# A change to a kernel

A Trainium2 kernel in raw Bass. Each change is traced through the code before it is run; then its result is given, and at the end why.

## The inputs

From the reference program:

~~~python
kernel_name = 'mk_dlrm_tower_d1_rec_r8_9b7a50'
~~~

The reference program's inputs, by name, type and shape:

~~~text
r_bottom_mlp_out: float32 [2048, 128]
ids: int32 [2048, 27]
tbl_0: float32 [1250, 128]
tbl_1: float32 [1250, 128]
tbl_2: float32 [125000, 128]
tbl_3: float32 [1250, 128]
tbl_4: float32 [1000, 128]
tbl_5: float32 [1250, 128]
tbl_6: float32 [12500, 128]
tbl_7: float32 [1000, 128]
tbl_8: float32 [1250, 128]
tbl_9: float32 [1000, 128]
tbl_10: float32 [1250, 128]
tbl_11: float32 [1000, 128]
tbl_12: float32 [1000, 128]
tbl_13: float32 [1250, 128]
tbl_14: float32 [1250, 128]
tbl_15: float32 [1000, 128]
tbl_16: float32 [1250, 128]
tbl_17: float32 [12500, 128]
tbl_18: float32 [12500, 128]
tbl_19: float32 [12500, 128]
tbl_20: float32 [1000, 128]
tbl_21: float32 [1250, 128]
tbl_22: float32 [12500, 128]
tbl_23: float32 [1250, 128]
tbl_24: float32 [1000, 128]
tbl_25: float32 [12500, 128]
tbl_26: float32 [12500, 128]
W_top1: float32 [607, 512]
b_top1: float32 [512]
W_top2: float32 [512, 256]
b_top2: float32 [256]
W_top3: float32 [256, 1]
~~~

## The kernel

This version passes the check below. Parts that the changes do not touch are left out, as marked.

~~~python
from contextlib import ExitStack
import concourse.bass as bass
from concourse import mybir
F32 = mybir.dt.float32
F32R = mybir.dt.float32r
I32 = mybir.dt.int32
U32 = mybir.dt.uint32
ALU = mybir.AluOpType
ACT = mybir.ActivationFunctionType
P = 128
QUADS = 4
QS = P // QUADS
HALF = 2 * P
BANK = 512
BANKS = 5
SELECTED = 10
SPAN = 8
RING = 5
TILE_SLOTS = 2
ID_SLOTS = 10
STAGE_OF = [0, 1, 2, 3, 0, 1, 2, 3, 0, 1]
def table_chunks(rows):
    chunks = -(-rows // P)
# ... lines 24 to 26 left out
def dlrm_tower(nc, bottom, ids, sel_ids, gather_tables, select_tables, w_top1, b_top1, w_top2, b_top2, w_top3, out):
    B, D = bottom.shape
    NGA, NSEL = len(gather_tables), len(select_tables)
    NF = NGA + NSEL
    HALVES = B // HALF
    TILES = 2 * HALVES
    PAIRS = NF * (NF - 1) // 2
    H1, H2 = w_top1.shape[1], w_top2.shape[1]
    M1, M2 = H1 // P, H2 // P
    QN = HALF // QUADS
    assert D == P and w_top1.shape[0] == D + PAIRS + D and NF < QS and M1 == 4 and M2 == 2
    NG = NF - 1
    PAIR_ROWS = [min(P, PAIRS - a) for a in range(0, PAIRS, P)]
    CH = len(PAIR_ROWS)
    X_ORDER = [CH] + list(reversed(range(CH)))
    ONES = PAIR_ROWS[-1]
    X_ROWS = PAIR_ROWS[:-1] + [ONES + 1, D]
    PACKS = []
    for f in range(1, NF):
        k, g = f * (f - 1) // 2, 0
        while g < f:
            n = min(f - g, P - k % P)
            PACKS.append((f, g, n, k // P, k % P))
# ... lines 50 to 59 stand in the diff
    shapes = sorted({t.shape[0] for t in select_tables})
    FOURS = []
    for rows in shapes:
        of_shape = [i for i in range(NSEL) if select_tables[i].shape[0] == rows]
# ... lines 64 to 66 left out
    CHUNKS = [table_chunks(t.shape[0])[1] for t in select_tables]
    CHUNK_AT = [sum(CHUNKS[:i]) for i in range(NSEL)]
    TWOS = [(four[a:a + 2], k, chunks) for four, k, chunks in FOURS for a in range(0, len(four), 2)]
    TWOS = TWOS[:1] + TWOS[-1:] + TWOS[1:-2] + [([i], k, chunks) for four, k, chunks in TWOS[-2:-1] for i in four]
# ... lines 71 to 76 left out
    SETS = [TWOS] + [FOURS] * (HALVES - 1)
    ONEHOTS = [[(j, c) for j, (_, _, chunks) in enumerate(sets) for c in range(chunks)] for sets in SETS]
    OH_AT = [sum(len(one) for one in ONEHOTS[:h]) for h in range(HALVES + 1)]
    ROW_IDS = sorted({c for _, _, c in FOURS})
    ROW_AT = {c: sum(x for x in ROW_IDS if x < c) for c in ROW_IDS}
    GRAMS = P // QUADS // SPAN
    TWO = QUADS // 2
    SIDE = P // 2
    ROWS = SIDE + TWO * NF
    COLS = TWO * NG
    def rows_behind(h, j):
        if h:
            return {len(FOURS) - 2: range(NGR - 1), len(FOURS) - 1: range(NGR - 1, NGR)}.get(j, range(0))
# ... lines 90 to 101 stand in the diff
        claim(*key)
        signal(*key)
    def take_select(h, j):
        for b in range(-(-len(SETS[h][j][0]) // 2)):
            claim("select", h, j, b)
    def take_rows(t, groups=range(NGR)):
# ... lines 108 to 124 stand in the diff
            take_rows(t, [g])
    take_gram(0)
    take_gram(1)
    take_select(1, 0)
    take_rows(2)
    take_select(1, 1)
    take_select(1, 2)
# ... lines 132 to 154 stand in the diff
    out_v = out.rearrange("(m s t b) one -> t m s (b one)", s=QUADS, t=2, b=QS)
    grams = nc.dram_tensor("grams", [TILES, QUADS, NF, NG, QS], F32, kind="Internal").ap()
    with ExitStack() as ctx:
        def sb(name, shape, dt=F32):
            return ctx.enter_context(nc.sbuf_tensor(name, shape, dt))
        def sem(name):
            return ctx.enter_context(nc.semaphore(name))
        ident = sb("ident", [P, P])
# ... lines 163 to 165 left out
        onehot = sb("onehot", [P, RING, 4 * HALF], F32R)
        tab_hi = sb("tab_hi", [P, sum(CHUNKS), D], F32R)
        tab_lo = sb("tab_lo", [P, sum(CHUNKS), D], F32R)
        emb = sb("emb", [P, TILE_SLOTS, NGA, D])
        embT = sb("embT", [P, 2, P, NF])
        inter = sb("inter", [P, COLS, QS])
        misc = sb("misc", [P, (CH + 1) * HALF])
        with nc.sbuf_tensor("raw_hi", [P, M1 + 2, HALF], F32) as raw_hi, nc.sbuf_tensor("raw_lo", [P, M1 + 2, HALF], F32) as raw_lo:
# ... lines 174 to 200 stand in the diff
        row_idf = ctx.enter_context(nc.psum_tensor("row_idf", [P, sum(ROW_IDS)], F32))
        gram = ctx.enter_context(nc.psum_tensor("gram", [P, 2, SPAN, SIDE], F32))
        hi_banks = gram[:, :, :, :].rearrange("p n q c -> p n (q c)")
        ids_loaded = [sem("ids_loaded_first"), sem("ids_loaded_second"), sem("ids_loaded_rest")]
        ids_bc_first = [sem(f"ids_bc_first_{j}") for j in range(len(TWOS))]
        ids_bc_loaded = [sem(f"ids_bc_loaded_{j}") for j in range(len(FOURS))]
        row_id_ready = sem("row_id_ready")
# ... lines 208 to 213 left out
        piece_hi = sem("piece_hi")
        w1_loaded = [sem(f"w1_loaded_{c}") for c in range(CH + 1)]
        w2_loaded = sem("w2_loaded")
        w1_bot_summed = sem("w1_bot_summed")
        w1_hi_ready = sem("w1_hi_ready")
        w1_split = sem("w1_split")
        ones_ready = sem("ones_ready")
# ... lines 221 to 226 stand in the diff
        onehot_used = sem("onehot_used")
        filled = sem("filled")
        freed = [sem(f"freed_{b}") for b in range(BANKS)]
        grammed = sem("grammed")
# ... lines 231 to 236 stand in the diff
        bot_loaded = sem("bot_loaded")
        bottom_hi_ready = sem("bottom_hi_ready")
        y_stored = sem("y_stored")
        block = ctx.enter_context(nc.Block())
        def bank(*key):
            return work[:, use[key][0], :]
        def is_filled(eng, *key):
            eng.wait_ge(filled, fill[key])
        def is_freed(eng, *key):
            eng.wait_ge(freed[use[key][0]], use[key][1] + 1)
        def freeing(*key):
            return freed[use[key][0]]
        def by_tile(*key):
            return bank(*key)[:, 0:HALF].rearrange("d (s t b) -> d t s b", s=QUADS, t=2)
        def load_packs_of_tile(eng, t, packs, loaded):
            at = t % 2 * QUADS
            for f, g, n, c, k in packs:
                eng.dma_start(packed[k:k + n, c, at * QS:(at + QUADS) * QS].rearrange("k (s n) -> k s n", s=QUADS),
                              grams[t, :, f, g:g + n, :].rearrange("s k n -> k s n")).then_inc(loaded[c], 16)
        def store_quads(eng, t, quads):
            for q in quads:
                row, col = q // TWO * SIDE + q % TWO * NF, q % TWO * NG
# ... lines 259 to 265 left out
        def _(sp):
# ... lines 267 to 275 left out
            for n, i in enumerate(TABLE_ORDER):
# ... lines 277 to 284 left out
                k, chunks = table_chunks(select_tables[i].shape[0])
# ... lines 286 to 300 left out
            for j, (four, _, _) in enumerate(FOURS):
                sp.wait_ge(onehot_ready, max(n for n, (two, _) in enumerate(ONEHOTS[0]) if SETS[0][two][0][0] in four) + 1)
                load_ids(1, j)
                if j == 0:
                    load_w1(X_ORDER[CH])
                    sp.dma_start(raw_w2[:, 1, :, :], w_top2.rearrange("(c p) n -> p c n", p=P)).then_inc(w2_loaded, 16)
            sp.wait_ge(table_hi, NSEL)
            sp.wait_ge(table_lo, len(PIECES))
            sp.dma_start(bot[:, :, :], bottom_v[0]).then_inc(bot_loaded, 16)
            for h in range(HALVES):
                if 0 < h < HALVES - 1:
# ... lines 312 to 332 stand in the diff
                    sp.wait_ge(ones_ready, 1)
                if h + 1 < HALVES:
                    load_packs(sp, h, PACKS, packs_loaded)
                else:
                    load_packs_of_tile(sp, 2 * h + 1, SP_PACKS, packs_loaded)
            is_freed(sp, "y", 0)
            sp.dma_start(out_v[0], y_rows[0:HALVES, :].rearrange("m (s b) -> m s b", s=QUADS)).then_inc(y_stored, 16)
            sp.wait_ge(y_stored, 32)
        @block.gpsimd
        def _(pool):
# ... lines 343 to 348 left out
            for t in range(TILES):
# ... lines 350 to 353 left out
                for g, features in enumerate(GROUPS):
                    if t >= TILE_SLOTS:
                        is_filled(pool, "rows", t - TILE_SLOTS, g)
                    for f in features:
                        pool.indirect_dma_start(
                            out=emb[:, t % TILE_SLOTS, f, :], out_offset=None, in_=gather_tables[f],
                            in_offset=bass.IndirectOffsetOnAxis(ap=ids_all[:, t % ID_SLOTS, f:f + 1].bitcast(U32), axis=0),
# ... lines 361 to 367 stand in the diff
        def _(pe):
            def take_bank(*key):
                b, n = use[key]
                if n:
                    pe.wait_ge(freed[b], n)
                return work[:, b, :]
            def select(h, j):
                four, k, chunks = SETS[h][j]
                banks = [take_bank("select", h, j, b) for b in range(-(-len(four) // 2))]
                for c in range(chunks):
                    at = OH_AT[h] + ONEHOTS[h].index((j, c))
                    pe.wait_ge(onehot_ready, at + 1)
                    for i, f in enumerate(four):
                        if h == 0 and c == 0:
                            pe.wait_ge(table_hi, TABLE_ORDER.index(f) + 1)
                        if h == 0 and c % PIECE == 0:
                            pe.wait_ge(table_lo, PIECE_AT[TABLE_ORDER.index(f), c] + 1)
                        out = banks[i // 2][:, i % 2 * HALF:(i % 2 + 1) * HALF]
                        for part in (tab_hi, tab_lo):
                            mm = nc.tensor.matmul(out, part[0:k, CHUNK_AT[f] + c, :], onehot[0:k, at % RING, i * HALF:(i + 1) * HALF],
                                                  start=(c == 0 and i % 2 == 0 and part is tab_hi),
                                                  stop=(c == chunks - 1 and part is tab_lo), skip_group_check=True)
                    mm.then_inc(onehot_used, 1)
            def rows(t, groups):
                for g in groups:
                    features = GROUPS[g]
                    pe.wait_ge(gathered[t % TILE_SLOTS][g], (t // TILE_SLOTS + 1) * 16 * len(features))
                    out = take_bank("rows", t, g)
                    for j, f in enumerate(features):
                        last = nc.tensor.transpose(out[:, j * P:(j + 1) * P], emb[:, t % TILE_SLOTS, f, :], ident[:, :])
                    last.then_inc(filled, 1)
            def products(t, us):
                for b, n in enumerate(upto["gram", t]):
                    pe.wait_ge(freed[b], n)
                for u in us:
                    n = t * GRAMS + u
                    if n >= 2:
                        pe.wait_ge(extracted, n - 1)
                    for q in range(SPAN):
                        a = (u * SPAN + q) * QUADS
                        for side in range(2):
                            two = tile_embT(t)[:, a + side * TWO:a + (side + 1) * TWO, :]
                            last = nc.tensor.matmul(gram[side * SIDE:side * SIDE + TWO * NF, n % 2, q, 0:COLS], two.rearrange("d s f -> d (s f)"),
                                                    two[:, :, 0:NG], start=True, stop=True)
                    last.then_inc(grammed, 1)
            def bottom_rows(h):
                pe.wait_ge(bot_loaded, (h + 1) * 16)
                out = take_bank("bottom", h)
# ... lines 416 to 460 stand in the diff
                select(0, j)
                for t, g in FIRST_ROWS[j]:
                    rows(t, [g])
            products(0, range(GRAMS))
            select(1, 0)
            products(1, range(GRAMS))
            rows(2, range(NGR))
            select(1, 1)
            select(1, 2)
            products(2, range(GRAMS))
# ... lines 471 to 497 stand in the diff
            is_filled(eng, "rows", t, g)
            copy(tile_embT(t)[:, :, f:f + k],
                 bank("rows", t, g)[:, 0:k * P].rearrange("d (f n) -> d n f", n=P)).then_inc(freeing("rows", t, g), 1)
        @block.vector
        def _(dve):
            dve.memset(ident[:, :], 0.0).then_inc(ident_zeroed, 1)
# ... lines 504 to 506 left out
            def split_piece(p):
                n, a, count = PIECES[p]
                i = TABLE_ORDER[n]
                rows = slice(CHUNK_AT[i] + a, CHUNK_AT[i] + a + count)
# ... lines 511 to 513 left out
            def one_hot(h, n):
                j, c = ONEHOTS[h][n]
                four, k, chunks = SETS[h][j]
                at = OH_AT[h] + n
# ... lines 518 to 527 left out
            def sum_w1_bottom():
                dve.wait_ge(w1_loaded[CH], 32)
                nc.vector.tensor_tensor(raw_w1[:, 1, CH, :], raw_w1[:, 1, CH, :], raw_w1[:, 0, CH, :], ALU.add).then_inc(w1_bot_summed, 1)
            def split_w1(c):
                k = X_ROWS[c]
                dve.wait_ge(w1_hi_ready, X_ORDER.index(c) + 1)
                nc.vector.tensor_tensor(w1_lo[0:k, c, :], raw_w1[0:k, 1, c, :], w1_hi[0:k, c, :].bitcast(F32), ALU.subtract).then_inc(w1_split, 1)
            def split_w2():
# ... lines 536 to 571 stand in the diff
                    for i in SETS[0][j][0]:
                        split_piece(PIECE_AT[TABLE_ORDER.index(i), c // PIECE * PIECE])
            for n in range(len(ONEHOTS[1])):
                if n == RING:
                    sum_w1_bottom()
                if n == 8 + RING:
# ... lines 578 to 580 left out
                    dve.wait_ge(table_hi, NSEL)
                    dve.memset(packed[ONES // QS * QS:ONES + 1, CH - 1, :], 1.0).then_inc(ones_ready, 1)
                one_hot(1, n)
            split_bottom(0)
# ... lines 585 to 605 stand in the diff
                n, a, count = PIECES[p]
                act.wait_ge(table_staged[STAGE_OF[n]], 32 * STAGE_OF[:n + 1].count(STAGE_OF[n]))
                if p >= 2:
                    act.wait_ge(table_lo, p - 1)
                nc.scalar.copy(hi_banks[0:K, p % 2, 0:count * D].bitcast(F32R), stage[STAGE_OF[n]][0:K, a * D:(a + count) * D]).then_inc(piece_hi, 1)
            def round_table(n):
                i = TABLE_ORDER[n]
                rows = slice(CHUNK_AT[i], CHUNK_AT[i] + CHUNKS[i])
                nc.scalar.copy(tab_hi[0:K, rows, :].rearrange("p c d -> p (c d)"), stage[STAGE_OF[n]][0:K, 0:CHUNKS[i] * D]).then_inc(table_hi, 1)
            def round_first(j):
                for p in PIECES_OF[j][:2]:
                    round_piece(p)
                round_table(PIECES[PIECES_OF[j][0]][0])
            def round_others(j):
                if len(TWOS[j][0]) > 1:
# ... lines 621 to 630 stand in the diff
                    act.wait_ge(w1_bot_summed, 1)
                else:
                    act.wait_ge(w1_loaded[c], 32 if c == CH - 1 else 16)
                nc.scalar.copy(w1_hi[0:k, c, :], raw_w1[0:k, 1, c, :]).then_inc(w1_hi_ready, 1)
            def round_w2():
                act.wait_ge(w2_loaded, 16)
                nc.scalar.copy(w2_hi[:, :, :].rearrange("p c n -> p (c n)"), raw_w2[:, 1, :, :].rearrange("p c n -> p (c n)")).then_inc(w2_hi_ready, 1)
            def select_out(h, j):
                four, k, chunks = SETS[h][j]
                act.wait_ge(onehot_used, OH_AT[h] + max(x for x, one in enumerate(ONEHOTS[h]) if one[0] == j) + 1)
                for b in range(-(-len(four) // 2)):
                    two = four[2 * b:2 * b + 2]
                    f, n = NGA + two[0], len(two)
                    chosen = bank("select", h, j, b)[:, 0:n * HALF].rearrange("d (f i p) -> d i p f", f=n, p=P)
                    if h == 1:
                        nc.scalar.copy(tile_embT(2)[:, :, f:f + n], chosen[:, 0, :, :])
                        nc.scalar.copy(tile_embT(3)[:, :, f:f + n], chosen[:, 1, :, :]).then_inc(freeing("select", h, j, b), 1)
                    else:
                        nc.scalar.copy(embT[:, :, :, f:f + n], chosen).then_inc(freeing("select", h, j, b), 1)
            def extract(t, u):
                n = t * GRAMS + u
                act.wait_ge(grammed, n + 1)
                if t:
                    act.wait_ge(stored, 16 * QUADS * t)
                nc.scalar.copy(inter[0:ROWS, :, u * SPAN:(u + 1) * SPAN],
# ... lines 656 to 662 stand in the diff
                    k = X_ROWS[c]
                    act.wait_ge(packs_loaded[c], 16 * PACKS_OF[c] * (h + 1))
# ... lines 665 to 687 stand in the diff
            def rows_all(t):
                for g in range(NGR):
                    rows_out(act, nc.scalar.copy, t, g)
            def extract_all(t):
                for u in range(GRAMS):
                    extract(t, u)
            round_first(0)
            round_others(0)
            round_first(1)
            for j in range(len(TWOS)):
                if j + 1 < len(TWOS):
                    round_others(j + 1)
# ... lines 700 to 707 stand in the diff
            for c in X_ORDER:
                round_w1(c)
            round_w2()
# ... lines 711 to 714 left out
            select_out(1, 2)
            extract_all(2)
            round_bottom(0)
# ... lines 718 to 751 stand in the diff
            act.dma_start(out_v[1], y_rows[HALVES:, :].rearrange("m (s b) -> m s b", s=QUADS)).then_inc(y_stored, 16)
NF = 27
D = 128
def kernel(**inputs):
# ... lines 756 to 761 left out
    def take(name, a):
        a = _np.ascontiguousarray(a)
        arrays[f"in_{name}"] = a
        return nc.dram_tensor(f"in_{name}", a.shape, _mybir.dt.from_np(a.dtype), kind="ExternalInput").ap()
# ... lines 766 to 768 left out
    order = gathered + selected
    w = _np.asarray(inputs["W_top1"])
    pairs = [(max(order[f], order[g]), min(order[f], order[g])) for f in range(NF) for g in range(f)]
    at = [D + a * (a - 1) // 2 + b for a, b in pairs]
# ... lines 773 to 785 left out
~~~

## The check

Each version is built for the chip and then run in the instruction-level simulator with its race detector on. The run must end, and the outputs must be finite and agree with the reference within bounds. A version can fail by a data race, a semaphore race, a deadlock, NaN or inf, wrong values, a read of memory that it has not written, or a refusal by the build. The simulator fills memory that was never written with NaN and refuses most reads of bytes that still belong to an earlier tile.

## Change 1, to the kernel above

~~~diff
--- before.py
+++ after.py
@@ -50,10 +50,11 @@
             k, g = k + n, g + n
     PACKS.sort(key=lambda pack: -pack[3])
     PACKS_OF = [len([pack for pack in PACKS if pack[3] == c]) for c in range(CH)]
-    POOL_PACKS = PACKS[5::6]
+    POOL_PACKS = PACKS[2::5]
     SP_PACKS, ACT_PACKS = [[pack for pack in PACKS if pack not in POOL_PACKS][n::2] for n in range(2)]
-    EARLY_PACKS = [PACKS[n::2] for n in range(2)]
-    POOL_PACKS_OF, EARLY_POOL_OF = [[len([pack for pack in packs if pack[3] == c]) for c in range(CH)] for packs in (POOL_PACKS, EARLY_PACKS[1])]
+    EARLY_POOL, EARLY_ACT = PACKS[1::4], PACKS[3::7]
+    EARLY_SP = [pack for pack in PACKS if pack not in EARLY_POOL + EARLY_ACT]
+    POOL_PACKS_OF, EARLY_POOL_OF = [[len([pack for pack in packs if pack[3] == c]) for c in range(CH)] for packs in (POOL_PACKS, EARLY_POOL)]
     assert CH == 3
     NGR = -(-NGA // 4)
     GROUPS = [list(range(g * NGA // NGR, (g + 1) * NGA // NGR)) for g in range(NGR)]
@@ -90,12 +91,16 @@
         return range(0)
     FIRST_ROWS = [[], [(0, 0)], [(0, 1), (0, 2)], [(0, 3), (0, 4)], [(1, 0), (1, 1)], [(1, 2), (1, 3), (1, 4)]]
     assert len(TWOS) == len(FIRST_ROWS) and NGR == 5 and len(FOURS) == 3 and HALVES > 3
+    TAIL = TILES - 3
+    LAST_ROWS = [range(0, 2), range(2, NGR - 1), range(NGR - 1, NGR)]
     SET_START = [four[0] for four, _, _ in TWOS]
-    use, fill, used, upto = {}, {}, [0] * BANKS, {}
+    use, fill, used, upto, embedded = {}, {}, [0] * BANKS, {}, [0] * BANKS
     def claim(*key):
         n = use["next"] = use.get("next", -1) + 1
         use[key] = (n % BANKS, used[n % BANKS])
         used[n % BANKS] += 1
+        if key[0] in ("select", "rows"):
+            embedded[n % BANKS] = used[n % BANKS]
     def signal(*key):
         fill[key] = len(fill) + 1
     def take(*key):
@@ -108,17 +113,7 @@
         for g in groups:
             take("rows", t, g)
     def take_gram(t):
-        upto["gram", t] = list(used)
-    def take_mlp(h, *layers):
-        for layer in layers:
-            for m in range({"mlp1": 2, "mlp2": M2, "mlp3": 1}[layer]):
-                take(layer, h, m)
-    def claim_mlp1(h):
-        for m in range(2):
-            claim("mlp1", h, m)
-    def signal_mlp1(h):
-        for m in range(2):
-            signal("mlp1", h, m)
+        upto["gram", t] = list(embedded)
     for j in range(len(TWOS)):
         take_select(0, j)
         for t, g in FIRST_ROWS[j]:
@@ -132,23 +127,48 @@
     take_gram(2)
     take("bottom", 0)
     take_rows(3)
+    take("mlp1", 0)
+    take("mlp1", 1)
+    take("turn", 0)
     take_gram(3)
-    take_mlp(0, "mlp1")
-    take("bottom", 1)
+    take("mlp2", 0)
     for h in range(2, HALVES):
-        for j in range(len(SETS[h])):
-            take_select(h, j)
-            take_rows(2 * h, rows_behind(h, j))
-        take("bottom", h)
+        b, a, last = 2 * h - 3, 2 * h - 2, h + 1 == HALVES
+        take_select(h, 0)
+        take_select(h, 1)
+        take_rows(2 * h, rows_behind(h, 1))
+        take("turn", b)
+        take_select(h, 2)
+        take_rows(2 * h, rows_behind(h, 2))
+        take("mlp2", b)
+        take("bottom", h - 1)
         take_gram(2 * h)
-        take_mlp(h - 2, "mlp2", "mlp3")
-        take_rows(2 * h + 1)
-        take_gram(2 * h + 1)
-        take_mlp(h - 1, "mlp1")
-    claim_mlp1(HALVES - 1)
-    take_mlp(HALVES - 2, "mlp2", "mlp3")
-    signal_mlp1(HALVES - 1)
-    take_mlp(HALVES - 1, "mlp2", "mlp3")
+        if last:
+            take("mlp1", a)
+            take("bottom", h)
+            take_rows(2 * h + 1, LAST_ROWS[0])
+            take("turn", a)
+            take_rows(2 * h + 1, LAST_ROWS[1])
+            take("mlp2", a)
+            take_rows(2 * h + 1, LAST_ROWS[2])
+            take_gram(2 * h + 1)
+        else:
+            take_rows(2 * h + 1)
+            take("mlp1", a)
+            take("mlp1", a + 1)
+            take("turn", a)
+            take_gram(2 * h + 1)
+            take("mlp2", a)
+    take("mlp1", TILES - 3)
+    take("turn", TILES - 3)
+    take("mlp1", TILES - 2)
+    take("mlp2", TILES - 3)
+    claim("mlp1", TILES - 1)
+    take("turn", TILES - 2)
+    take("mlp2", TILES - 2)
+    signal("mlp1", TILES - 1)
+    take("turn", TILES - 1)
+    take("mlp2", TILES - 1)
     take("y", 0)
     ids_v = ids.rearrange("(n p) f -> p n f", p=P)
     bottom_v = bottom.rearrange("(m b p) d -> m p b d", b=HALF // P, p=P)
@@ -174,27 +194,38 @@
             pass
         with nc.sbuf_tensor("embT_third", [P, P, NF], F32) as embT_third:
             pass
-        with (nc.sbuf_tensor("raw_x", [P, 2, M1 + 2, HALF], F32), nc.sbuf_tensor("raw_h2", [P, M2, HALF], F32), nc.sbuf_tensor("raw_w1", [P, 2, CH + 1, H1], F32) as raw_w1,
+        with (nc.sbuf_tensor("raw_x", [P, 2, M1 + 2, HALF], F32), nc.sbuf_tensor("raw_bc", [P, 2, H2], F32), nc.sbuf_tensor("raw_w1", [P, 2, CH + 1, H1], F32) as raw_w1,
               nc.sbuf_tensor("raw_w2", [P, 2, M1, H2], F32) as raw_w2):
             pass
         x_hi = sb("x_hi", [P, M1 + 2, HALF], F32R)
         x_lo = sb("x_lo", [P, M1 + 2, HALF], F32R)
-        h2 = sb("h2", [P, M2, HALF])
+        b2_bc = sb("b2_bc", [P, H2])
+        w3_bc = sb("w3_bc", [P, H2])
         w1_hi = sb("w1_hi", [P, CH + 1, H1], F32R)
         w1_lo = sb("w1_lo", [P, CH + 1, H1], F32R)
         w2_hi = sb("w2_hi", [P, M1, H2], F32R)
         w2_lo = sb("w2_lo", [P, M1, H2], F32R)
-        small = sb("small", [P, 2 * M2])
-        w3, b2 = small[:, 0:M2], small[:, M2:2 * M2]
-        assert P * NF <= 2 * (M1 + 2) * HALF + M2 * HALF
+        assert P * NF <= 2 * (M1 + 2) * HALF + 2 * H2
         y = row_id[:, 0:TILES].bitcast(F32)
         y_rows = misc[0:TILES, CH * HALF:CH * HALF + P]
         packed = misc[:, 0:CH * HALF].rearrange("p (c n) -> p c n", c=CH)
         bot = misc[:, CH * HALF:(CH + 1) * HALF].rearrange("p (b d) -> p b d", d=D)
-        PAIRS_AT, ODD_AT, H1_AT = 2, M1 + 1, [3, 4, 1, 2]
+        BOTTOM_AT, PAIRS_AT, H1_AT = 0, 1, M1
         stage = [misc, inter[:, :, :].rearrange("p c n -> p (c n)")] + [raw[:, 1:, :].rearrange("p c n -> p (c n)") for raw in (raw_hi, raw_lo)]
         assert max(CHUNKS) * D <= min(COLS * QS, (M1 + 1) * HALF) and D * (HALF // P) == HALF and CH == 3 and len(TABLE_ORDER) == len(STAGE_OF)
         assert all(CHUNKS[i] * D <= (CH + 1) * HALF for n, i in enumerate(TABLE_ORDER) if STAGE_OF[n] == 0)
+        def h1_raw(t):
+            return emb[:, 0, (t - TAIL) * M1:(t - TAIL + 1) * M1, :].rearrange("p c d -> p (c d)") if t >= TAIL else raw_hi[:, H1_AT:, :].rearrange("p c n -> p (c n)")
+        def h1_hi(t):
+            return onehot[:, t - TAIL, 0:H1] if t >= TAIL else x_hi[:, H1_AT:, :].rearrange("p c n -> p (c n)")
+        def h1_lo(t):
+            return onehot[:, t - TAIL, H1:2 * H1] if t >= TAIL else x_lo[:, H1_AT:, :].rearrange("p c n -> p (c n)")
+        def scaled(t):
+            return emb[:, 0, 3 * M1 + (t - TAIL - 1) * M2:3 * M1 + (t - TAIL) * M2, :].rearrange("p c d -> p (c d)") if t > TAIL else raw_lo[:, H1_AT, :]
+        def bottom_hi(h):
+            return onehot[:, RING - 1, 0:HALF] if h + 1 == HALVES else x_hi[:, BOTTOM_AT, :]
+        def bottom_lo(h):
+            return onehot[:, RING - 1, HALF:2 * HALF] if h + 1 == HALVES else x_lo[:, BOTTOM_AT, :]
         def tile_embT(t):
             return embT_third if t == 2 else embT[:, 0 if t == 3 else t % 2, :, :]
         work = ctx.enter_context(nc.psum_tensor("work", [P, BANKS, BANK], F32))
@@ -221,6 +252,7 @@
         w2_hi_ready = sem("w2_hi_ready")
         w2_split = sem("w2_split")
         h1_hi_ready = sem("h1_hi_ready")
+        y_ready = sem("y_ready")
         weights_loaded = sem("weights_loaded")
         gathered = [[sem(f"gathered_{t}_{g}") for g in range(NGR)] for t in range(TILE_SLOTS)]
         onehot_ready = sem("onehot_ready")
@@ -231,6 +263,7 @@
         extracted = sem("extracted")
         stored = sem("stored")
         packs_loaded = [sem(f"packs_loaded_{c}") for c in range(CH)]
+        packs_early = [sem(f"packs_early_{c}") for c in range(CH)]
         packs_pool = [sem(f"packs_pool_{c}") for c in range(CH)]
         packed_hi_ready = sem("packed_hi_ready")
         packed_split = sem("packed_split")
@@ -312,21 +345,20 @@
                     sp.wait_ge(onehot_ready, OH_AT[h + 1])
                     for j in range(len(FOURS)):
                         load_ids(h + 1, j)
+                if h:
+                    is_filled(sp, "bottom", h - 1)
+                    sp.dma_start(bot[:, :, :], bottom_v[h]).then_inc(bot_loaded, 16)
                 store(2 * h)
                 if 2 * h + 2 == TILES - ID_SLOTS:
                     is_filled(sp, "rows", 2 * h + 1, NGR - 1)
                     sp.dma_start(ids_all[:, 0:2 * h + 2, :], ids_v[:, ID_SLOTS:, :]).then_inc(ids_loaded[2], 16)
-                if 0 < h < HALVES - 1:
-                    n = h if h > 1 else 0
-                    is_filled(sp, "bottom", n)
-                    sp.dma_start(bot[:, :, :], bottom_v[n + 1]).then_inc(bot_loaded, 16)
+                if h == 1:
+                    for row, wide in ((b_top2, b2_bc), (w_top3.rearrange("n one -> (n one)"), w3_bc)):
+                        sp.dma_start(wide[:, :], row.rearrange("(o n) -> o n", o=1).to_broadcast([P, H2])).then_inc(weights_loaded, 16)
                 if h + 1 == HALVES:
                     sp.wait_ge(packed_split, CH * h)
-                    load_packs_of_tile(sp, 2 * h, EARLY_PACKS[0], packs_loaded)
+                    load_packs_of_tile(sp, 2 * h, EARLY_SP, packs_early)
                 store(2 * h + 1)
-                if h == 1:
-                    is_filled(sp, "bottom", 1)
-                    sp.dma_start(bot[:, :, :], bottom_v[2]).then_inc(bot_loaded, 16)
                 if 0 < h < HALVES - 1:
                     sp.wait_ge(packed_split, CH * h)
                 elif h == 0:
@@ -361,7 +393,7 @@
                         ).then_inc(gathered[t % TILE_SLOTS][g], 16)
             pool.wait_ge(packed_split, CH * (HALVES - 1))
             pool.wait_ge(stored, 16 * QUADS * (TILES - 1))
-            load_packs_of_tile(pool, TILES - 2, EARLY_PACKS[1], packs_pool)
+            load_packs_of_tile(pool, TILES - 2, EARLY_POOL, packs_pool)
             pool.wait_ge(stored, 16 * QUADS * TILES)
             load_packs_of_tile(pool, TILES - 1, POOL_PACKS, packs_pool)
         @block.tensor
@@ -416,45 +448,40 @@
                 for b in range(HALF // P):
                     last = nc.tensor.transpose(out[:, b * P:(b + 1) * P], bot[:, b, :], ident[:, :])
                 last.then_inc(filled, 1)
-            def mlp1(h, chunks=X_ORDER):
-                if h == 0:
+            def mlp1(t, chunks=X_ORDER):
+                h, side = t // 2, slice(t % 2 * P, (t % 2 + 1) * P)
+                if t == 0:
                     pe.wait_ge(w1_split, CH + 1)
-                blocks = [(take_bank if X_ORDER[0] in chunks else bank)("mlp1", h, m // 2)[:, m % 2 * HALF:(m % 2 + 1) * HALF] for m in range(M1)]
+                out = (take_bank if X_ORDER[0] in chunks else bank)("mlp1", t)
                 for c in chunks:
-                    n = X_ORDER.index(c)
-                    k, at = X_ROWS[c], h % 2 * ODD_AT if c == CH else PAIRS_AT + c
+                    n, k = X_ORDER.index(c), X_ROWS[c]
                     if c == CH:
                         is_freed(pe, "bottom", h)
+                        hi, lo = bottom_hi(h)[:, side], bottom_lo(h)[:, side]
                     else:
-                        pe.wait_ge(packed_split, h * CH + n)
-                    for m, out in enumerate(blocks):
-                        cols = slice(m * P, (m + 1) * P)
-                        nc.tensor.matmul(out, w1_hi[0:k, c, cols], x_hi[0:k, at, :], start=(n == 0 and m % 2 == 0), stop=False, skip_group_check=True)
-                        nc.tensor.matmul(out, w1_hi[0:k, c, cols], x_lo[0:k, at, :], start=False, stop=False, skip_group_check=True)
-                        last = nc.tensor.matmul(out, w1_lo[0:k, c, cols], x_hi[0:k, at, :], start=False, stop=(n == CH), skip_group_check=True)
-                        if n == CH and m % 2:
-                            last.then_inc(filled, 1)
-            def mlp2(h):
-                if h == 0:
-                    pe.wait_ge(weights_loaded, 16 * 2)
+                        pe.wait_ge(packed_split, h * CH + n if h + 1 < HALVES else (h + t % 2) * CH + n)
+                        hi, lo = x_hi[0:k, PAIRS_AT + c, side], x_lo[0:k, PAIRS_AT + c, side]
+                    nc.tensor.matmul(out, hi, w1_hi[0:k, c, :], start=(n == 0), stop=False, skip_group_check=True)
+                    nc.tensor.matmul(out, hi, w1_lo[0:k, c, :], start=False, stop=False, skip_group_check=True)
+                    last = nc.tensor.matmul(out, lo, w1_hi[0:k, c, :], start=False, stop=(n == CH), skip_group_check=True)
+                if X_ORDER[-1] in chunks:
+                    last.then_inc(filled, 1)
+            def turn(t):
+                is_freed(pe, "mlp1", t)
+                out = take_bank("turn", t)
+                for c in range(M1):
+                    last = nc.tensor.transpose(out[:, c * P:(c + 1) * P], h1_raw(t)[:, c * P:(c + 1) * P], ident[:, :])
+                last.then_inc(filled, 1)
+            def mlp2(t):
+                if t == 0:
                     pe.wait_ge(w2_split, 1)
-                for m in range(M2):
-                    out = take_bank("mlp2", h, m)[:, 0:HALF]
-                    for c in range(M1):
-                        if m == 0:
-                            is_freed(pe, "mlp1", h, c // 2)
-                        cols, at = slice(m * P, (m + 1) * P), H1_AT[c]
-                        nc.tensor.matmul(out, w2_hi[:, c, cols], x_hi[:, at, :], start=(c == 0), stop=False)
-                        nc.tensor.matmul(out, w2_hi[:, c, cols], x_lo[:, at, :], start=False, stop=False)
-                        last = nc.tensor.matmul(out, w2_lo[:, c, cols], x_hi[:, at, :], start=False, stop=(c == M1 - 1))
-                    last.then_inc(filled, 1)
-            def mlp3(h):
-                out = take_bank("mlp3", h, 0)
-                for c in range(M2):
-                    is_freed(pe, "mlp2", h, c)
-                    for t in range(HALF // P):
-                        last = nc.tensor.matmul(out[:, t:t + 1], h2[:, c, t * P:(t + 1) * P], w3[:, c:c + 1],
-                                                start=(c == 0 and t == 0), stop=(c == M2 - 1), skip_group_check=True)
+                out = take_bank("mlp2", t)[:, 0:H2]
+                is_freed(pe, "turn", t)
+                for c in range(M1):
+                    hi, lo = h1_hi(t)[:, c * P:(c + 1) * P], h1_lo(t)[:, c * P:(c + 1) * P]
+                    nc.tensor.matmul(out, hi, w2_hi[:, c, :], start=(c == 0), stop=False)
+                    nc.tensor.matmul(out, hi, w2_lo[:, c, :], start=False, stop=False)
+                    last = nc.tensor.matmul(out, lo, w2_hi[:, c, :], start=False, stop=(c == M1 - 1))
                 last.then_inc(filled, 1)
             pe.wait_ge(ident_ready, 1)
             for j in range(len(TWOS)):
@@ -471,27 +498,49 @@
             bottom_rows(0)
             rows(3, range(NGR))
             mlp1(0)
+            mlp1(1)
+            turn(0)
             products(3, range(GRAMS))
-            bottom_rows(1)
+            mlp2(0)
             for h in range(2, HALVES):
-                for j in range(len(FOURS)):
-                    select(h, j)
-                    rows(2 * h, rows_behind(h, j))
-                bottom_rows(h)
-                mlp2(h - 2)
+                b, a = 2 * h - 3, 2 * h - 2
+                select(h, 0)
+                select(h, 1)
+                rows(2 * h, rows_behind(h, 1))
+                turn(b)
+                select(h, 2)
+                rows(2 * h, rows_behind(h, 2))
+                mlp2(b)
+                bottom_rows(h - 1)
                 products(2 * h, range(GRAMS))
-                mlp3(h - 2)
-                rows(2 * h + 1, range(NGR))
-                mlp1(h - 1)
-                products(2 * h + 1, range(GRAMS))
-            mlp1(HALVES - 1, X_ORDER[:1])
-            mlp2(HALVES - 2)
-            mlp3(HALVES - 2)
-            mlp1(HALVES - 1, X_ORDER[1:])
-            mlp2(HALVES - 1)
-            mlp3(HALVES - 1)
+                if h + 1 < HALVES:
+                    rows(2 * h + 1, range(NGR))
+                    mlp1(a)
+                    mlp1(a + 1)
+                    turn(a)
+                    products(2 * h + 1, range(GRAMS))
+                    mlp2(a)
+            mlp1(TILES - 4)
+            bottom_rows(HALVES - 1)
+            rows(TILES - 1, LAST_ROWS[0])
+            turn(TILES - 4)
+            rows(TILES - 1, LAST_ROWS[1])
+            mlp2(TILES - 4)
+            rows(TILES - 1, LAST_ROWS[2])
+            products(TILES - 1, range(GRAMS))
+            mlp1(TILES - 3)
+            mlp1(TILES - 1, X_ORDER[:1])
+            turn(TILES - 3)
+            mlp1(TILES - 2)
+            mlp2(TILES - 3)
+            turn(TILES - 2)
+            mlp1(TILES - 1, X_ORDER[1:2])
+            mlp2(TILES - 2)
+            mlp1(TILES - 1, X_ORDER[2:])
+            turn(TILES - 1)
+            mlp2(TILES - 1)
             out = take_bank("y", 0)
-            is_freed(pe, "mlp3", HALVES - 1, 0)
+            pe.wait_ge(y_ready, TILES)
             nc.tensor.transpose(out[0:TILES, 0:P], y, ident[:, :]).then_inc(filled, 1)
         def rows_out(eng, copy, t, g):
             f, k = GROUPS[g][0], len(GROUPS[g])
@@ -536,36 +585,55 @@
                 dve.wait_ge(w2_hi_ready, 1)
                 nc.vector.tensor_tensor(w2_lo[:, :, :].rearrange("p c n -> p (c n)"), raw_w2[:, 1, :, :].rearrange("p c n -> p (c n)"),
                                         w2_hi[:, :, :].bitcast(F32).rearrange("p c n -> p (c n)"), ALU.subtract).then_inc(w2_split, 1)
-            def split_h1(h):
-                for b in range(M1 // 2):
-                    at = H1_AT[2 * b]
-                    dve.wait_ge(h1_hi_ready, h * (M1 // 2) + b + 1)
-                    nc.vector.scalar_tensor_tensor(out=x_lo[:, at:at + 2, :].rearrange("p m n -> p (m n)"), in0=bank("mlp1", h, b), scalar=0.0,
-                                                   in1=x_hi[:, at:at + 2, :].bitcast(F32).rearrange("p m n -> p (m n)"),
-                                                   op0=ALU.max, op1=ALU.subtract).then_inc(freeing("mlp1", h, b), 1)
-            def relu2_last():
-                h = HALVES - 2
-                for m in range(M2):
-                    is_filled(dve, "mlp2", h, m)
-                    nc.vector.tensor_scalar(h2[:, m, :], bank("mlp2", h, m)[:, 0:HALF], b2[:, m:m + 1], 0.0, ALU.add, ALU.max).then_inc(freeing("mlp2", h, m), 1)
-            def round_last(c):
-                h, k = HALVES - 1, X_ROWS[c]
-                is_filled(dve, "mlp2", h - 1, M2 - 1)
-                dve.wait_ge(packs_loaded[c], 16 * (PACKS_OF[c] * (h + 2) - POOL_PACKS_OF[c] - EARLY_POOL_OF[c]))
-                dve.wait_ge(packs_pool[c], 16 * (POOL_PACKS_OF[c] + EARLY_POOL_OF[c]))
-                nc.vector.tensor_copy(x_hi[0:k, PAIRS_AT + c, :], packed[0:k, c, :]).then_inc(packed_hi_ready, 1)
+            def split_h1(t):
+                dve.wait_ge(h1_hi_ready, t + 1)
+                if 0 < t < TAIL:
+                    dve.wait_ge(y_ready, t)
+                nc.vector.tensor_tensor(h1_lo(t), bank("turn", t), h1_hi(t).bitcast(F32), ALU.subtract).then_inc(freeing("turn", t), 1)
+            def add_b2(t):
+                if t == 0:
+                    dve.wait_ge(weights_loaded, 16 * 2)
+                if t:
+                    dve.wait_ge(y_ready, t)
+                is_filled(dve, "mlp2", t)
+                nc.vector.tensor_tensor(scaled(t), bank("mlp2", t)[:, 0:H2], b2_bc[:, :], ALU.add).then_inc(freeing("mlp2", t), 1)
+            def result(t):
+                at = t % 2 * HALVES + t // 2
+                is_freed(dve, "mlp2", t)
+                nc.vector.scalar_tensor_tensor(out=scaled(t), in0=scaled(t), scalar=0.0, in1=w3_bc[:, :], op0=ALU.max, op1=ALU.mult,
+                                               accum_out=y[:, at:at + 1]).then_inc(y_ready, 1)
+            def round_last(t, c):
+                side, k = slice(t % 2 * P, (t % 2 + 1) * P), X_ROWS[c]
+                is_filled(dve, "mlp1", t - 2)
+                if t + 1 < TILES:
+                    dve.wait_ge(packs_early[c], 16 * (PACKS_OF[c] - EARLY_POOL_OF[c]))
+                    dve.wait_ge(packs_pool[c], 16 * EARLY_POOL_OF[c])
+                else:
+                    dve.wait_ge(packs_loaded[c], 16 * (PACKS_OF[c] * HALVES - POOL_PACKS_OF[c]))
+                    dve.wait_ge(packs_pool[c], 16 * (EARLY_POOL_OF[c] + POOL_PACKS_OF[c]))
+                nc.vector.tensor_copy(x_hi[0:k, PAIRS_AT + c, side], packed[0:k, c, side]).then_inc(packed_hi_ready, 1)
+            def relu_last(t):
+                is_filled(dve, "mlp1", t)
+                nc.vector.tensor_scalar(h1_raw(t), bank("mlp1", t), 0.0, None, ALU.max).then_inc(freeing("mlp1", t), 1)
+            def round_h1_last(t):
+                is_filled(dve, "turn", t)
+                nc.vector.tensor_copy(h1_hi(t), bank("turn", t)).then_inc(h1_hi_ready, 1)
+            def split_packed_last(t, chunks):
+                side = slice(t % 2 * P, (t % 2 + 1) * P)
+                for c in chunks:
+                    n, k = X_ORDER[1:].index(c), X_ROWS[c]
+                    round_last(t, c)
+                    dve.wait_ge(packed_hi_ready, (HALVES - 1 + t % 2) * CH + n + 1)
+                    nc.vector.tensor_tensor(x_lo[0:k, PAIRS_AT + c, side], packed[0:k, c, side], x_hi[0:k, PAIRS_AT + c, side].bitcast(F32), ALU.subtract).then_inc(packed_split, 1)
             def split_packed(h):
                 for n, c in enumerate(X_ORDER[1:]):
-                    if h + 1 == HALVES:
-                        round_last(c)
                     k = X_ROWS[c]
                     dve.wait_ge(packed_hi_ready, h * CH + n + 1)
                     nc.vector.tensor_tensor(x_lo[0:k, PAIRS_AT + c, :], packed[0:k, c, :], x_hi[0:k, PAIRS_AT + c, :].bitcast(F32), ALU.subtract).then_inc(packed_split, 1)
             def split_bottom(h):
-                at = h % 2 * ODD_AT
                 dve.wait_ge(bottom_hi_ready, h + 1)
-                nc.vector.tensor_tensor(x_lo[:, at, :].rearrange("d (t s b) -> d t s b", t=2, s=QUADS), by_tile("bottom", h),
-                                        x_hi[:, at, :].bitcast(F32).rearrange("d (t s b) -> d t s b", t=2, s=QUADS), ALU.subtract).then_inc(freeing("bottom", h), 1)
+                nc.vector.tensor_tensor(bottom_lo(h).rearrange("d (t s b) -> d t s b", t=2, s=QUADS), by_tile("bottom", h),
+                                        bottom_hi(h).bitcast(F32).rearrange("d (t s b) -> d t s b", t=2, s=QUADS), ALU.subtract).then_inc(freeing("bottom", h), 1)
             for n, (j, c) in enumerate(ONEHOTS[0]):
                 one_hot(0, n)
                 if c % PIECE == PIECE - 1 or c == SETS[0][j][2] - 1:
@@ -585,21 +653,44 @@
             split_packed(0)
             for g in range(1, NGR, 2):
                 rows_out(dve, nc.vector.tensor_copy, 3, g)
+            split_h1(0)
             for h in range(2, HALVES):
+                b, a = 2 * h - 3, 2 * h - 2
                 for n in range(len(ONEHOTS[h])):
                     if n == RING:
-                        if h == 2:
-                            split_bottom(1)
-                        split_h1(h - 2)
+                        add_b2(b - 1)
                     one_hot(h, n)
-                split_bottom(h)
+                result(b - 1)
+                split_h1(b)
+                split_bottom(h - 1)
                 split_packed(h - 1)
-                for g in range(1, NGR, 2):
-                    rows_out(dve, nc.vector.tensor_copy, 2 * h + 1, g)
-            split_h1(HALVES - 2)
-            relu2_last()
-            split_packed(HALVES - 1)
-            split_h1(HALVES - 1)
+                add_b2(b)
+                result(b)
+                if h + 1 < HALVES:
+                    for g in range(1, NGR, 2):
+                        rows_out(dve, nc.vector.tensor_copy, 2 * h + 1, g)
+                    split_h1(a)
+            split_bottom(HALVES - 1)
+            rows_out(dve, nc.vector.tensor_copy, TILES - 1, 1)
+            split_h1(TILES - 4)
+            rows_out(dve, nc.vector.tensor_copy, TILES - 1, 3)
+            add_b2(TILES - 4)
+            result(TILES - 4)
+            split_packed_last(TILES - 2, X_ORDER[1:])
+            relu_last(TILES - 3)
+            round_h1_last(TILES - 3)
+            split_h1(TILES - 3)
+            relu_last(TILES - 2)
+            add_b2(TILES - 3)
+            result(TILES - 3)
+            split_packed_last(TILES - 1, X_ORDER[1:2])
+            split_h1(TILES - 2)
+            split_packed_last(TILES - 1, X_ORDER[2:])
+            add_b2(TILES - 2)
+            result(TILES - 2)
+            split_h1(TILES - 1)
+            add_b2(TILES - 1)
+            result(TILES - 1)
         @block.scalar
         def _(act):
             def round_piece(p):
@@ -621,10 +712,6 @@
                     round_table(PIECES[PIECES_OF[j][-1]][0])
                 for p in PIECES_OF[j][2:]:
                     round_piece(p)
-            def load_small():
-                with nc.allow_non_contiguous_dma(reason="a few hundred elements"):
-                    act.dma_start(w3[:, :], w_top3.rearrange("(c p) one -> p (c one)", p=P)).then_inc(weights_loaded, 16)
-                    act.dma_start(b2[:, :], b_top2.rearrange("(c p) -> p c", p=P)).then_inc(weights_loaded, 16)
             def round_w1(c):
                 k = X_ROWS[c]
                 if c == CH:
@@ -656,7 +743,7 @@
                                gram[0:ROWS, n % 2, :, 0:COLS].rearrange("f q g -> f g q")).then_inc(extracted, 1)
             def round_packed(h):
                 if h:
-                    is_filled(act, "mlp2", h - 1, M2 - 1)
+                    is_filled(act, "mlp1", 2 * h - 1)
                 else:
                     act.wait_ge(ones_ready, 1)
                 for c in X_ORDER[1:]:
@@ -665,23 +752,17 @@
                     nc.scalar.copy(x_hi[0:k, PAIRS_AT + c, :], packed[0:k, c, :]).then_inc(packed_hi_ready, 1)
             def round_bottom(h):
                 is_filled(act, "bottom", h)
-                if h > 1:
-                    is_filled(act, "mlp1", h - 2, 1)
-                nc.scalar.copy(x_hi[:, h % 2 * ODD_AT, :].rearrange("d (t s b) -> d t s b", t=2, s=QUADS), by_tile("bottom", h)).then_inc(bottom_hi_ready, 1)
-            def relu1(h):
-                for b in range(M1 // 2):
-                    at = H1_AT[2 * b]
-                    is_filled(act, "mlp1", h, b)
-                    nc.scalar.activation(x_hi[:, at:at + 2, :].rearrange("p m n -> p (m n)"), bank("mlp1", h, b), ACT.Relu).then_inc(h1_hi_ready, 1)
-            def relu2(h, ms=range(M2)):
-                if h == 0:
-                    act.wait_ge(weights_loaded, 16 * 2)
-                for m in ms:
-                    is_filled(act, "mlp2", h, m)
-                    nc.scalar.activation(h2[:, m, :], bank("mlp2", h, m)[:, 0:HALF], ACT.Relu, bias=b2[:, m:m + 1]).then_inc(freeing("mlp2", h, m), 1)
-            def result(h):
-                is_filled(act, "mlp3", h, 0)
-                nc.scalar.copy(y.rearrange("p (t m) -> p t m", t=2)[:, :, h], bank("mlp3", h, 0)[:, 0:HALF // P]).then_inc(freeing("mlp3", h, 0), 1)
+                if 0 < h < HALVES - 1:
+                    is_filled(act, "mlp1", 2 * h - 1)
+                nc.scalar.copy(bottom_hi(h).rearrange("d (t s b) -> d t s b", t=2, s=QUADS), by_tile("bottom", h)).then_inc(bottom_hi_ready, 1)
+            def relu1(t):
+                if 0 < t < TAIL:
+                    is_filled(act, "mlp2", t - 1)
+                is_filled(act, "mlp1", t)
+                nc.scalar.activation(h1_raw(t), bank("mlp1", t), ACT.Relu).then_inc(freeing("mlp1", t), 1)
+            def round_h1(t):
+                is_filled(act, "turn", t)
+                nc.scalar.copy(h1_hi(t), bank("turn", t)).then_inc(h1_hi_ready, 1)
             def rows_even(t):
                 for g in range(0, NGR, 2):
                     rows_out(act, nc.scalar.copy, t, g)
@@ -700,8 +781,6 @@
                 select_out(0, j)
                 if j + 2 < len(TWOS):
                     round_first(j + 2)
-                elif j + 2 == len(TWOS):
-                    load_small()
                 for t, g in FIRST_ROWS[j]:
                     rows_out(act, nc.scalar.copy, t, g)
             extract_all(0)
@@ -718,34 +797,46 @@
             round_packed(0)
             rows_even(3)
             relu1(0)
+            round_h1(0)
             extract_all(3)
-            round_bottom(1)
             for h in range(2, HALVES):
+                b, a = 2 * h - 3, 2 * h - 2
                 act.wait_ge(grammed, 2 * h * GRAMS)
-                for j in range(len(FOURS)):
-                    select_out(h, j)
-                    for g in rows_behind(h, j):
-                        rows_out(act, nc.scalar.copy, 2 * h, g)
-                round_bottom(h)
+                relu1(b)
+                select_out(h, 0)
+                select_out(h, 1)
+                for g in rows_behind(h, 1):
+                    rows_out(act, nc.scalar.copy, 2 * h, g)
+                round_h1(b)
+                select_out(h, 2)
+                for g in rows_behind(h, 2):
+                    rows_out(act, nc.scalar.copy, 2 * h, g)
+                round_bottom(h - 1)
                 round_packed(h - 1)
-                for u in range(GRAMS):
-                    extract(2 * h, u)
-                    if u < M2:
-                        relu2(h - 2, [u])
-                result(h - 2)
-                rows_even(2 * h + 1)
-                relu1(h - 1)
-                extract_all(2 * h + 1)
+                extract_all(2 * h)
+                if h + 1 < HALVES:
+                    rows_even(2 * h + 1)
+                    relu1(a)
+                    round_h1(a)
+                    extract_all(2 * h + 1)
             last = HALVES - 1
+            relu1(TILES - 4)
+            round_bottom(last)
+            rows_out(act, nc.scalar.copy, TILES - 1, 0)
+            round_h1(TILES - 4)
+            rows_out(act, nc.scalar.copy, TILES - 1, 2)
+            rows_out(act, nc.scalar.copy, TILES - 1, 4)
+            act.wait_ge(packed_split, CH * last)
+            act.wait_ge(stored, 16 * QUADS * (TILES - 1))
+            load_packs_of_tile(act, TILES - 2, EARLY_ACT, packs_early)
+            extract_all(TILES - 1)
             act.wait_ge(extracted, TILES * GRAMS)
             store_quads(act, TILES - 1, range(TWO, QUADS))
-            act.wait_ge(packed_split, CH * last)
             act.wait_ge(stored, 16 * QUADS * TILES)
             load_packs_of_tile(act, TILES - 1, ACT_PACKS, packs_loaded)
-            result(last - 1)
-            relu1(last)
-            relu2(last)
-            result(last)
+            round_h1(TILES - 2)
+            relu1(TILES - 1)
+            round_h1(TILES - 1)
             is_filled(act, "y", 0)
             nc.scalar.copy(y_rows, bank("y", 0)[0:TILES, 0:P]).then_inc(freeing("y", 0), 1)
             is_freed(act, "y", 0)
~~~

### Trace

1. Diff in order.
- Pack lists: POOL_PACKS becomes `PACKS[2::5]`; EARLY_POOL, EARLY_ACT and EARLY_SP replace EARLY_PACKS.
- Claims: `embedded` counts feed `upto`; per-tile mlp1, turn and mlp2 replace the per-half layers.
- Memory: b2_bc and w3_bc replace h2 and small; the x_hi slots move; tail buffers come from emb slot 0 and onehot.
- Semaphores: y_ready and packs_early are new.
- SP: the bot load moves before store(2h), and two broadcast weight loads are added.
- Pool loads EARLY_POOL, then POOL_PACKS, on packs_pool.
- PE, DVE and ACT bodies are rewritten per tile.

2. Do the three early lists split PACKS? NF = 27 gives PAIRS = 351 and chunk limits at 128 and 256. By the PACKS loop, f = 1..15 give one pack each in chunk 0. f = 16 starts at k = 120 and splits 8 and 8. f = 17..22 lie in chunk 1. f = 23 starts at k = 253 and splits 3 and 20. f = 24..26 lie in chunk 2. The counts are 16, 8 and 4, so 28 packs. After `PACKS.sort(key=lambda pack: -pack[3])`, indices 0-3 are chunk 2, 4-11 are chunk 1 and 12-27 are chunk 0.

3. `EARLY_POOL, EARLY_ACT = PACKS[1::4], PACKS[3::7]`. The first is indices 1, 5, 9, 13, 17, 21, 25. The second is 3, 10, 17, 24. Index 17 is in both, a chunk 0 pack (f = 6 by stable order: index 12 is f = 1). EARLY_SP leaves out the union of 10, so it has 18. In total 18 + 4 + 7 = 29 loads are issued for 28 packs.

4. Are the two loads of index 17 ordered? Pool: `pool.wait_ge(stored, 16 * QUADS * (TILES - 1))`, then `load_packs_of_tile(pool, TILES - 2, EARLY_POOL, packs_pool)`. ACT: the same threshold, then `load_packs_of_tile(act, TILES - 2, EARLY_ACT, packs_early)`. Both write `packed[k:k + n, c, 0:128]` with the same k, n and c. Neither issuer waits on packs_pool or packs_early. The Trainium skill's DMA page says that nothing orders DMAs across the 16 engines, and that only a completion semaphore does. Two unordered writes meet on the same bytes, on every schedule. Equal data does not order them.

5. The counts that follow. round_last(TILES-2, 0) waits packs_early[0] ≥ 16*(16 - 4) = 192. Increments on it: of the 16 chunk 0 packs EARLY_POOL holds 13, 17, 21, 25 and EARLY_ACT holds 17, 24, so EARLY_SP holds 11 and ACT 2, which makes 13*16 = 208. Then 192 can be met while one pack is missing. That is a semaphore race too, at a wait later than the writes.

6. Is packs_pool sound? For chunk 2 the early list has index 1 and the late list (2, 7, 12, 17, 22, 27) has index 2. DVE waits `packs_pool[c], 16 * EARLY_POOL_OF[c]` = 16. Pool issues the late packs after stored reaches 64*TILES, and that chain (PE products(TILES-1), ACT extract, stores) never passes DVE's round_last(TILES-2). So the late +16 can meet the early wait: a second semaphore race.

7. Do bank claims match PE order? Start: mlp1 0, mlp1 1, turn 0, gram 3, mlp2 0 on both sides. Middle h = 2: select 0, select 1, rows, turn 1, select 2, rows, mlp2 1, bottom 1, gram 4 match. Tail: calling mlp1(TILES-3)'s bank x, mlp1(TILES-1) is claimed at x+4, whose previous user is rows group 4, already filled. Signals run mlp1 T-3, turn T-3, mlp1 T-2, mlp2 T-3, turn T-2, mlp2 T-2, mlp1 T-1, turn T-1, mlp2 T-1. PE increments in that order, since `if X_ORDER[-1] in chunks` withholds it from the partial calls. No cycle shows.

8. Is the h1 aliasing safe? raw_hi and x_hi share bytes. relu1 writes h1_raw, turn reads it, and round_h1 waits `is_filled(act, "turn", t)` before it overwrites. relu1(t) waits for mlp2(t-1). `scaled` lies on x_lo slot 4; add_b2 waits for mlp2 to be filled, and split_h1 waits for y_ready t. These close.

9. Tail buffers: NGR = 5 and 17 gathered features give emb slot 0 room for rows 0-15. Its last gather is tile TILES-2, transposed before mlp1(TILES-3). onehot slots 0-2 and 4 are written after select(HALVES-1, 2). Each slot has 1024 elements = 2*H1. Fine.

10. b2_bc and w3_bc overlap embT_third (3456 of 3584 elements). Their loads stand after store(2) at h == 1. The body of store is left out; its name and the extract counts point to a wait on extraction of tile 2, but that line is not printed.

11. Operands: split_h1 and add_b2 take one PSUM input each. mlp1 writes 512 fp32, one bank. result waits `is_freed(dve, "mlp2", t)` before it reads scaled. Legal. x_hi halves: round_last(t) waits for mlp1(t-2), which covers its side.

12. Weighing: the doubled pack 17 gives two unordered DMA writes of the same packed rows on every schedule, met before DVE reads packs_early or packs_pool. The two semaphore races come at those later waits, and are the rival reports. The forecast is a data race on packed.

Verdict before the run: it fails with a data race (chance of passing: 5 in 100).

### Result

The version failed with a data race.

~~~text
RaceCondition: Single-core race (core 0)
WRITE(misc) without proper synchronization with prior op WRITE(misc) that updates packs_pool_0 to 32, but this WRITE only waited on packs_pool_0 >= 0. Both are SDMA packets (numbered per (queue, engine) ring, over the whole run, in the order their producers registered them): prior is packets on SWDGE queue 0 (qPoolDynamic) engines 6,7,8,9,10,11 (#276 on engine 0); current is packets on HWDGE queue of Activation (qActDynamicHW) engines 0,1,2,3,4,5 (#2 on engine 0): different DMA queues, and nothing but a waited semaphore orders packets across queues. Remedy: wait the earlier DMA's semaphore bef [cut]
Prior Instruction I-1383 :  PL DMACopy out=[dt.float32@misc_set+15360:[[1024, 6], [32, 4], [1, 32]]] in=[dt.float32@grams_set+1262976:[[32, 6], [22464, 4], [1, 32]]] queue=qPoolDynamic mode=Copy oob_is_err=True cce_op=AluOpType.bypass single_packet=False ant_dge_precooked=False  update:S[packs_pool_0]+=16
Current Instruction I-6681 : ACT DMACopy out=[dt.float32@misc_set+15360:[[1024, 6], [32, 4], [1, 32]]] in=[dt.float32@grams_set+1262976:[[32, 6], [22464, 4], [1, 32]]] queue=qActDynamicHW mode=Copy oob_is_err=True cce_op=AluOpType.bypass single_packet=False ant_dge_precooked=True  update:S[packs_early_0]+=16
~~~

## Trying a fix

Steps 3 and 4 found it: index 17 is the six-row pack at offset 15360 (`k` = 15). Pool's prior write takes packs_pool_0 to 32; Activation's current one updates packs_early_0. `PACKS[3::8]` makes the lists disjoint, curing step 5; separate late semaphores cure step 6.

~~~diff
--- before.py
+++ after.py
@@ -53,5 +53,5 @@
     POOL_PACKS = PACKS[2::5]
     SP_PACKS, ACT_PACKS = [[pack for pack in PACKS if pack not in POOL_PACKS][n::2] for n in range(2)]
-    EARLY_POOL, EARLY_ACT = PACKS[1::4], PACKS[3::7]
+    EARLY_POOL, EARLY_ACT = PACKS[1::4], PACKS[3::8]
     EARLY_SP = [pack for pack in PACKS if pack not in EARLY_POOL + EARLY_ACT]
     POOL_PACKS_OF, EARLY_POOL_OF = [[len([pack for pack in packs if pack[3] == c]) for c in range(CH)] for packs in (POOL_PACKS, EARLY_POOL)]
@@ -266,4 +266,5 @@
         packs_early = [sem(f"packs_early_{c}") for c in range(CH)]
         packs_pool = [sem(f"packs_pool_{c}") for c in range(CH)]
+        packs_late = [sem(f"packs_late_{c}") for c in range(CH)]
         packed_hi_ready = sem("packed_hi_ready")
         packed_split = sem("packed_split")
@@ -396,5 +397,5 @@
             load_packs_of_tile(pool, TILES - 2, EARLY_POOL, packs_pool)
             pool.wait_ge(stored, 16 * QUADS * TILES)
-            load_packs_of_tile(pool, TILES - 1, POOL_PACKS, packs_pool)
+            load_packs_of_tile(pool, TILES - 1, POOL_PACKS, packs_late)
         @block.tensor
         def _(pe):
@@ -611,5 +612,5 @@
                 else:
                     dve.wait_ge(packs_loaded[c], 16 * (PACKS_OF[c] * HALVES - POOL_PACKS_OF[c]))
-                    dve.wait_ge(packs_pool[c], 16 * (EARLY_POOL_OF[c] + POOL_PACKS_OF[c]))
+                    dve.wait_ge(packs_late[c], 16 * POOL_PACKS_OF[c])
                 nc.vector.tensor_copy(x_hi[0:k, PAIRS_AT + c, side], packed[0:k, c, side]).then_inc(packed_hi_ready, 1)
             def relu_last(t):
~~~

Indices 1 mod 4 and 3 mod 8 never meet, so 17 + 4 + 7 loads cover the 28 packs once, and chunk 0 gets exactly 192 on `packs_early`. Late Pool increments no longer reach the early wait. Three more semaphores should fit. The untested end of the run, with its aliased `emb` and `onehot` buffers and the accumulated result, may still hide a fault, but its waits and bank order trace cleanly. Chance of passing: 82 in 100.

The patched version passed the check.

The run confirms that the patched version passes the check; it was not run on a chip. The patch cures the doubled pack, and no run tested the `packs_late` hunks alone. All three issuers keep loading early packs, and three semaphores are spent. For step 6, a Pool wait on `packs_pool` before its late loads would also serve, with more order than separate semaphores.

## Why change 1 failed

The deciding rule, in the Trainium skill's DMA page and in the message, is that only a waited completion semaphore orders DMAs across queues. Before the change `PACKS[n::2]` dealt the early packs by parity, so the lists could not meet, and `packs_pool` had one wait, for the sum.

The reported pair copies equal data, so the overlap alone should leave the right bytes on a chip. The same doubled pack harms through the count of step 5: `round_last` can read packed before another pack has landed. Neither outcome was run on a chip.

The trace in hindsight. Steps 3 and 4 decided it, and the result confirms the pair of step 4. The recounts of steps 2 and 5 hold. Step 10 rested on the left-out body of `store`; the patched version keeps those loads, and it passed. The two semaphore races of steps 5 and 6 were not reported, so they rest on the printed code alone.

To carry over. When a list of DMA loads is dealt to several queues, write out which loads each queue gets: a load that two of them issue needs a waited semaphore between its two writes. Then compare each semaphore's increments with the number its wait names: an increment beyond that number must be ordered after the wait or after the increments that the wait counts.
